# SiLU expert feed-forward with residual, then softmax attention pooling over tokens

A Trainium2 kernel in raw Bass, and a series of changes to it. Each change is traced through the code, then its result is given.

The kernel works through `B` batches: PE transposes the tokens into `acc`, and for each weight tile forms seven block products (`XQ`, `WQ`), each as a `three_pass` over rounded parts and their remainders. ACT rounds operands and applies `Silu`, `Tanh` and `Exp`; DVE forms remainders, the gated hidden values and the residual sums in `xT`; GPSIMD combines the weights loaded into `raw`, and its `split` rounds some weights and forms their remainders. All eight PSUM banks (`acc`, `g_ps`, `e_ps`, `v_ps`) are reused across phases through aliases such as `SUM`, `MAXB` and `POOLED`. In the last phase `block_sums` gathers sums per block in `SUM`, `pooled` adds the part inside a block and the carried part in one bank of `POOLED`, and `finish` divides and writes the result into `x_nat`. Named semaphores order the engines, and on ACT, DVE and GPSIMD also dependent instructions of one engine.

## The inputs

The reference program's inputs, by name, type and shape:

~~~text
x: float32 [2, 1024, 256]
fside_Bx8_0: float32 [2, 8]
condB_sharedgateprob: float32 [2]
itok_B_0_2: int32 [2]
L0_cond_Wg: float32 [8, 256, 1024]
L0_cond_Wu: float32 [8, 256, 1024]
L0_cond_Wd: float32 [8, 1024, 256]
L0_cond_Sg: float32 [256, 1024]
L0_cond_Su: float32 [256, 1024]
L0_cond_Sd: float32 [1024, 256]
L1_cond_W1: float32 [256, 64]
L1_cond_b1: float32 [64]
L1_cond_v: float32 [64]
~~~

## The kernel

This version passes the check below. Parts that the changes do not touch are left out, as marked.

~~~python
from contextlib import ExitStack
from math import prod
import concourse.bass as bass
from concourse import mybir
F32 = mybir.dt.float32
F32R = mybir.dt.float32r
I32 = mybir.dt.int32
ALU = mybir.AluOpType
ACT = mybir.ActivationFunctionType
AX_X = mybir.AxisListType.X
P = 128
BANK = 512
NEG_INF = -1e30
XQ = {1: 0, 2: 1, 7: 2, 6: 3, 4: 4, 5: 5, 3: 6}
WQ = {1: 0, 2: 1, 3: 2, 5: 3, 7: 4, 6: 5, 4: 6}
NP = 7
def cond_resid_kernel(nc, x, fside, shared_gate, prompt_type, Wg, Wu, Wd, Sg, Su, Sd, W1, b1, v, out):
    B, S, D = x.shape
    E, _, F = Wg.shape
    A = W1.shape[1]
    KD = D // P
    NT = S // BANK
    NJ = S // P
    NEXP = E + 1
    FT = F // P
    CHUNK = 4
    FIRST = 8
    LAST = 12
    PAIR = 2
    LAG = 2
    HB = LAG + 1
    RING = 6
    RAWS = 2
    JB = BANK // D
    NB = NJ // JB
    PIECE = 2
    XA = D + 2
    LANES = (0, 32, 64)
    LANE = 32
    tiles = [(e, f) for e in range(NEXP) for f in range(FT)]
    uses, groups, turn_of = [], [], {}
    def turn(b, numbers):
        for k, n in enumerate(numbers):
            turn_of.setdefault(n, k)
            groups.append((b, n, k == 0, k == len(numbers) - 1))
# ... lines 46 to 52 left out
    NU, NG = len(uses), len(groups)
# ... lines 54 to 68 left out
    with ExitStack() as ctx:
        base = (nc.sbuf_base + 511) // 512 * 512
        cursor = [base]
        def place(name, shape, dt, offset):
            return nc.alloc_sbuf_tensor_at(name, shape, dt, offset=offset)
        def sb(name, shape, dt=F32):
            offset = cursor[0]
            cursor[0] += (prod(shape[1:]) * 4 + 31) // 32 * 32
            return place(name, shape, dt, offset)
        def bank(name):
            return ctx.enter_context(nc.psum_tensor(name, [P, BANK], F32))
        def sem(name):
            return ctx.enter_context(nc.semaphore(name))
# ... lines 82 to 166 left out
        for b in range(B):
# ... lines 168 to 184 left out
            at += P * 4
            x1.append(place(f"x1_{b}", [P, NJ, XA], F32, at))
            assert at + NJ * XA * 4 <= l1_at[b] + 5 * S * 4 + (NJ * XA * 4 + 511) // 512 * 512 + S * 4
        acc = [[bank(f"acc{d}{t}") for t in range(NT)] for d in range(KD)]
        g_ps = bank("g_ps")
        e_ps = bank("e_ps")
        v_ps = [bank(f"v_ps{i}") for i in range(2)]
        x_loaded = [[sem(f"x_loaded{b}{i}") for i in range(NJ // PIECE)] for b in range(B)]
        gates_loaded = sem("gates_loaded")
# ... lines 194 to 206 left out
        xs_split = [sem(f"xs_split{b}") for b in range(B)]
        staged_g = [sem(f"staged_g{s}") for s in range(RAWS)]
        staged_u = [sem(f"staged_u{s}") for s in range(RAWS)]
        staged_d = [sem(f"staged_d{s}") for s in range(RAWS)]
        t_step = sem("t_step")
        gu0_hi_done = sem("gu0_hi_done")
# ... lines 213 to 243 left out
        max_done = sem("max_done")
        max_copied = sem("max_copied")
        dve_l1 = sem("dve_l1")
        e_done = sem("e_done")
        diag_zeroed = sem("diag_zeroed")
        carry_exp = sem("carry_exp")
        carry_rounded = sem("carry_rounded")
        carry_done = sem("carry_done")
        prob_done = sem("prob_done")
        sum_done = sem("sum_done")
        sum_rounded = sem("sum_rounded")
        sum_copied = sem("sum_copied")
        pool_done = sem("pool_done")
        out_done = sem("out_done")
        stored = sem("stored")
        DVE_L1 = {}
        def dve_steps(b, *names):
            for name in names:
                DVE_L1[name, b] = len(DVE_L1) + 1
        HEAD = 2
        BLOCKS = ("blkmax", "diag", "before", "after")
        JOINS = ("bias", "max1", "max2")
        CARRIED = ("carg", "earg", "cmax")
        EDIAG = tuple(f"ediag{at}" for at in LANES)
        MAXIMA = ("neg", "negr", "negl", "neg0", "neg1")
        dve_steps(0, *BLOCKS, *JOINS, *CARRIED, *MAXIMA, "parg0", "parg1", *EDIAG)
        dve_steps(1, *BLOCKS, *JOINS, *CARRIED, *MAXIMA, *EDIAG, "parg0", "parg1")
        dve_steps(0, *(f"{n}{j}" for j in range(NJ) for n in ("den", "rden")))
        dve_steps(1, *(f"{n}{j}" for j in range(NJ) for n in ("den", "rden")))
        L1_AT = end_of_b[0] + LAG + 1
        X1 = [[e_ps, g_ps, g_ps, e_ps], [g_ps, e_ps, g_ps, e_ps]]
        COL = e_ps[:, 0:NJ]
        ROW = [ps[:, 0:P] for ps in (g_ps, acc[0][NT - 1])]
        BLK = [ps[:, 0:NJ] for ps in (e_ps, acc[1][NT - 1])]
        MAXB = [[e_ps, e_ps], [acc[d][NT - 1] for d in range(KD)]]
        SUM = [ps[:, 0:XA] for ps in (v_ps[0], g_ps)]
        POOLED = [v_ps[1], *(acc[d][0] for d in range(KD)), v_ps[0]]
        def weights(n):
            hi, lo = (wq_hi, wq_lo) if n % RING < RING // 2 else (wq_hi2, wq_lo2)
            return hi[:, n % RING % (RING // 2)], lo[:, n % RING % (RING // 2)]
        CONST_STEPS = 2 * NT + 2 + 4 + 2 + 1 + 3 + 1 + 1 + 1 + 1 + 6 + 3 + 3 + B * (2 + 4 + 6 + 3)
        SQ = {7: 0, 5: 1, 6: 2, 3: 3}
        BLOCK = {1: (0, 0), 2: (0, 1), 4: (1, 1)}
        ROUNDED = ((1, 2, 4, 7, 6, 5, 3), (1, 2, 7, 6, 4, 5, 3))
        def x_source(b, q):
            if q in SQ:
                return s_tmp[SQ[q]][:]
            t, k = BLOCK[q]
            return xT[:, b, k, t * BANK:(t + 1) * BANK] if b else acc[k][t][:]
        def h_of(t, i):
            return h1[:] if t else v_ps[i % 2][:]
        block = ctx.enter_context(nc.Block())
        def load_gu(queue, m):
            e, f = uses[m * PAIR]
            g, u = (Wg[e], Wu[e]) if e < E else (Sg, Su)
            s, cols = m % RAWS, slice(f * P, (f + PAIR) * P)
            queue.dma_start(raw[:, s, 1:3, :],
                            g[:, cols].rearrange("(k p) f -> p k f", p=P)).then_inc(staged_g[s], 16)
            queue.dma_start(raw[:, s, 0:4:3, :],
                            u[:, cols].rearrange("(k p) f -> p k f", p=P)).then_inc(staged_u[s], 16)
        def load_d(queue, m):
            e, f = uses[m * PAIR]
            d = Wd[e] if e < E else Sd
            queue.dma_start(raw_d[:, m % RAWS, :, :],
                            d[f * P:(f + PAIR) * P, :].rearrange("(j p) d -> p j d", p=P)).then_inc(staged_d[m % RAWS], 16)
        def load_x(queue, b, i):
            queue.dma_start(x_nat[:, b, i * PIECE:(i + 1) * PIECE, :], x_dram[b, i]).then_inc(x_loaded[b][i], 16)
        @block.sync
        def _(sp):
            for i in range(0, NJ // PIECE, NT):
                load_x(sp, 0, i)
            load_x(sp, 0, NJ // PIECE - 1)
            for i in range(NJ // PIECE):
                sp.wait_ge(x_loaded[0][i], 16)
            load_gu(sp, 1)
            sp.dma_start(probs[:], fside.unsqueeze(0).broadcast_to([P, B, E])).then_inc(gates_loaded, 16)
            sp.dma_start(sg[:], shared_gate.unsqueeze(0).broadcast_to([P, B])).then_inc(gates_loaded, 16)
            load_d(sp, 0)
            for i in range(NJ // PIECE):
                load_x(sp, 1, i)
            load_d(sp, 1)
            sp.dma_start(ptype_i[:], prompt_type.unsqueeze(0).broadcast_to([P, B])).then_inc(l1_loaded, 16)
            sp.dma_start(W1_sb[:, :, A:2 * A], W1.rearrange("(k p) a -> p k a", p=P)).then_inc(l1_loaded, 16)
            for t in range(NT):
                sp.dma_start(b1_sb[t * A:(t + 1) * A, :], b1.unsqueeze(1)).then_inc(l1_loaded, 16)
                sp.dma_start(v_sb[t * A:(t + 1) * A, t:t + 1], v.unsqueeze(1)).then_inc(l1_loaded, 16)
            for m in range(RAWS, NU // PAIR):
                sp.wait_ge(gu_split, (m - RAWS + 1) * PAIR)
                load_gu(sp, m)
                sp.wait_ge(d_split, (m - RAWS + 1) * PAIR)
                load_d(sp, m)
            for b in range(B):
                for i in range(NJ // PIECE):
                    sp.wait_ge(out_done, b * NJ + (i + 1) * PIECE)
                    sp.dma_start(out_dram[b, i], x_nat[:, b, i * PIECE:(i + 1) * PIECE, :]).then_inc(stored, 16)
            sp.wait_ge(stored, 16 * B * NJ // PIECE)
        @block.gpsimd
        def _(pool):
            steps = [0]
            t_steps = [0]
            def const(ins):
                steps[0] += 1
                ins.then_inc(const_step, 1)
                pool.wait_ge(const_step, steps[0])
            def t_made(ins):
                t_steps[0] += 1
                ins.then_inc(t_step, 1)
                pool.wait_ge(t_step, t_steps[0])
# ... lines 352 to 356 left out
            def split(src, hi, lo, n, hi_done, hi_count, lo_done):
                nc.gpsimd.tensor_tensor(hi, src, zero[:, 0:1].unsqueeze(2).broadcast_to([P, n, P]),
                                        ALU.add).then_inc(hi_done, 1)
                pool.wait_ge(hi_done, hi_count)
                nc.gpsimd.tensor_tensor(lo, src, hi.bitcast(F32), ALU.subtract).then_inc(lo_done, 1)
            def combine(s, cols):
                w = raw[:, s, :, cols]
                n = cols.stop - cols.start
                t_made(nc.gpsimd.tensor_tensor(w[:, 4:6, :], w[:, 1:4:2, :],
                                               w[:, 0:1, :].broadcast_to([P, 2, n]), ALU.subtract))
                t_made(nc.gpsimd.tensor_tensor(w[:, 6, :], w[:, 3, :], w[:, 4, :], ALU.add))
                t_made(nc.gpsimd.tensor_tensor(w[:, 7, :], w[:, 2, :], w[:, 6, :], ALU.subtract))
            def split_d(n):
                s, j = n // PAIR % RAWS, n % PAIR
                if j == 0:
                    pool.wait_ge(staged_d[s], (n // PAIR // RAWS + 1) * 16)
                if n >= RING:
                    pool.wait_ge(down_done[1], final_group[n - RING] + 1)
# ... lines 375 to 379 left out
            def combine_pair(m):
                s = m % RAWS
                pool.wait_ge(staged_g[s], (m // RAWS + 1) * 16)
                if m:
                    pool.wait_ge(staged_u[s], (m // RAWS + 1) * 16)
                    combine(s, slice(0, PAIR * P))
                    return
                hi, lo = weights(0)
                w = raw[:, s, :, 0:P]
                split(w[:, 1:3, :], hi[:, 0:2, :], lo[:, 0:2, :], 2, gu0_hi_done, 1, gu0_split)
                pool.wait_ge(staged_u[s], 16)
                combine(s, slice(0, P))
                split(w[:, 3:8, :], hi[:, 2:NP, :], lo[:, 2:NP, :], NP - 2, gu_hi_done, 1, gu_split)
                combine(s, slice(P, PAIR * P))
            def constants():
                for m, sign in ((before, 1), (after, -1)):
# ... lines 396 to 442 left out
            def make_gates():
                pool.wait_ge(gates_loaded, 2 * 16)
                nc.gpsimd.tensor_scalar(sg_rest[:], sg[:], -1.0, 1.0, ALU.mult, ALU.add).then_inc(gate_step, 1)
                nc.gpsimd.tensor_copy(gates[:, :, E:NEXP], sg[:].unsqueeze(2)).then_inc(gate_step, 1)
                pool.wait_ge(gate_step, 2)
                nc.gpsimd.tensor_tensor(gates[:, :, 0:E], probs[:], sg_rest[:].unsqueeze(2).broadcast_to([P, B, E]),
                                        ALU.mult).then_inc(gate_step, 1)
            EXTRA = {13: constants, 17: flags, 21: lambda: masks(0), 25: lambda: masks(1)}
# ... lines 451 to 460 left out
            for b in range(B):
                pool.wait_ge(p_done[3], end_of_b[b] + 1)
                nc.gpsimd.memset(x1[b][:, :, D:XA], 1.0).then_inc(x1_ones, 1)
                nc.gpsimd.memset(e_diag[b][:], 0.0).then_inc(diag_zeroed, 1)
        @block.scalar
        def _(act):
# ... lines 467 to 470 left out
            def copy_xT(b, *blocks):
                for t, k in blocks:
                    act.wait_ge(xT_done, (b * NT + t) * KD + k + 1)
                    nc.scalar.activation(xT[:, b, k, t * BANK:(t + 1) * BANK], acc[k][t][:],
                                         ACT.Copy).then_inc(xT_copied, 1)
            def round_x(b, q):
                if q in SQ:
                    act.wait_ge(s_done[b], SQ[q] + 1)
                elif b == 0:
                    act.wait_ge(xT_done, BLOCK[q][0] * KD + BLOCK[q][1] + 1)
                nc.scalar.activation(xs_hi[b][:, XQ[q], :], x_source(b, q), ACT.Copy).then_inc(xs_hi_done[b], 1)
            def round_w(n):
                act.wait_ge(t_step, 3 * (n // PAIR + 2 if n >= PAIR else n + 1))
                if n >= RING:
                    act.wait_ge(p_done[3], final_group[n - RING] + 1)
                elif n >= RING // 2:
                    act.wait_ge(xT_done, B * KD * NT)
                s, j = n // PAIR % RAWS, n % PAIR
                part = slice(2 if n == 1 else 0, NP)
                nc.scalar.activation(weights(n)[0][:, part, :], raw[:, s, 1 + part.start:8, j * P:(j + 1) * P],
                                     ACT.Copy).then_inc(gu_hi_done, 1)
            def seed(i):
                act.wait_ge(p_done[1], i + 1)
                if i >= 2:
                    act.wait_ge(h_split[0], i - 1)
                nc.scalar.activation(v_ps[i % 2][:], g_ps[:], ACT.Copy).then_inc(seeded, 1)
            def gate_first(i):
                act.wait_ge(p_done[2], i + 1)
                if i >= 2:
                    act.wait_ge(h_done[0], i - 1)
                nc.scalar.activation(silu0[:, i % 2, :], g_ps[:], ACT.Silu).then_inc(silu0_done, 1)
            def keep_p7(i):
                act.wait_ge(p_done[7], i + 1)
                if i:
                    act.wait_ge(up1_done, i)
                nc.scalar.activation(p7_sb[:], e_ps[:], ACT.Copy).then_inc(p7_copied, 1)
            def keep_v(i):
                act.wait_ge(p_done[6], i + 1)
                if i:
                    act.wait_ge(gate1_done, i)
                nc.scalar.activation(v_part[:], v_ps[i % 2][:], ACT.Copy).then_inc(v_copied, 1)
            def gate_second(i):
                act.wait_ge(gate1_done, i + 1)
                if i:
                    act.wait_ge(h_done[1], i)
                nc.scalar.activation(silu1[:], gate1[:], ACT.Silu).then_inc(silu1_done, 1)
            def round_h(t, i):
                act.wait_ge(h_done[t], i + 1)
                if i >= HB:
                    act.wait_ge(down_done[t], i - HB + 1)
                nc.scalar.activation(h_hi[t][:, i % HB, :], h_of(t, i), ACT.Copy).then_inc(h_hi_done[t], 1)
            def tanh(b):
                act.wait_ge(attn_done, b + 1)
                nc.scalar.activation(attnT[b][:], e_ps[:], ACT.Tanh, bias=b1_sb[:, 0:1]).then_inc(tanh_done, 1)
            def copy_col(b):
                act.wait_ge(col_done, b + 1)
                n = len(LANES)
                nc.scalar.activation(score_col[:, b, 0:n * LANE].rearrange("p (n j) -> p n j", j=LANE)[:, :, 0:NJ],
                                     COL.unsqueeze(1).broadcast_to([P, n, NJ]), ACT.Copy).then_inc(col_ready, 1)
            def copy_row(b):
                act.wait_ge(row_done, b + 1)
                nc.scalar.activation(row[b][:], ROW[b], ACT.Copy).then_inc(row_copied, 1)
                nc.scalar.activation(row_self[b][:], ROW[b], ACT.Identity,
                                     bias=f_self[:, b:b + 1]).then_inc(row_copied, 1)
            def copy_max(n):
                act.wait_ge(max_done, n + 1)
                nc.scalar.activation(carry[0][:, n * BANK:(n + 1) * BANK], MAXB[0][n][:],
                                     ACT.Copy).then_inc(max_copied, 1)
            def copy_x1(b, *banks):
                for n in banks:
                    act.wait_ge(x1_done, b * NB + n + 1)
                    nc.scalar.activation(x1[b][:, n * JB:(n + 1) * JB, 0:D],
                                         X1[b][n][:].rearrange("p (j d) -> p j d", d=D),
                                         ACT.Copy).then_inc(x1_copied, 1)
            def exp_blocks(b):
                act.wait_ge(dve_l1, DVE_L1["earg", b])
                nc.scalar.activation(e_blk[:, b, :], e_blk[:, b, :], ACT.Exp).then_inc(e_done, 1)
            def copy_sum(b):
                act.wait_ge(sum_done, b + 1)
                nc.scalar.activation(blk_sum[:, b, :], SUM[b], ACT.Copy).then_inc(sum_rounded, 1)
# ... lines 551 to 562 left out
            def round_carry(b, n):
                half = slice(n * BANK, (n + 1) * BANK)
                act.wait_ge(carry_exp, b * NJ + (n + 1) * BANK // P)
                act.wait_ge(max_done, (b + 1) * NT)
                nc.scalar.activation(carry_r[b][:, half], carry[b][:, half], ACT.Copy).then_inc(carry_rounded, 1)
            def exp_probs(b, blocks):
                act.wait_ge(col_ready, b + 1)
                for j in blocks:
                    act.wait_ge(dve_l1, DVE_L1[f"parg{j * P // BANK}", b])
                    nc.scalar.activation(probT[b][:, j, :], probT[b][:, j, :], ACT.Exp,
                                         bias=score_col[:, b, j:j + 1]).then_inc(prob_done, 1)
# ... lines 574 to 584 left out
            def second_bank(k):
                if k == 1:
                    copy_row(0)
                elif k in (2, 3):
                    copy_x1(0, k - 1)
# ... lines 590 to 593 left out
            seed(0)
            act.wait_ge(staged_g[0], 16)
            nc.scalar.activation(weights(1)[0][:, 0:2, :], raw[:, 0, 1:3, P:PAIR * P], ACT.Copy).then_inc(gu1_hi_done, 1)
            for q in (6, 5, 3):
                round_x(0, q)
# ... lines 599 to 645 left out
        def _(dve):
            nc.vector.memset(blank[:].bitcast(F32), 0.0).then_inc(blank_ready, 1)
            def half_of(b, t, k):
                return xT[:, b, k, t * BANK:(t + 1) * BANK]
            def combine_x(b, q):
# ... lines 651 to 662 left out
                elif q == 6:
                    dve.wait_ge(s_done[b], SQ[5] + 1)
                    ins = nc.vector.scalar_tensor_tensor(out=dst, in0=s1n, scalar=-1.0,
                                                         in1=acc[0][0][:] if b == 0 else a11,
                                                         op0=ALU.mult, op1=ALU.subtract)
                else:
                    dve.wait_ge(s_done[b], SQ[6] + 1)
                    ins = nc.vector.tensor_tensor(dst, a12, s2, ALU.subtract)
                ins.then_inc(s_done[b], 1)
            def rest_x(b, q):
                dve.wait_ge(xs_hi_done[b], ROUNDED[b].index(q) + 1)
                if b == 0 and q in BLOCK:
                    dve.wait_ge(xT_copied, tuple(BLOCK).index(q) + 1)
                nc.vector.tensor_tensor(xs_lo[b][:, XQ[q], :], x_source(b, q),
                                        xs_hi[b][:, XQ[q], :].bitcast(F32), ALU.subtract).then_inc(xs_split[b], 1)
            def rest_w(n):
                dve.wait_ge(gu_hi_done, n + 1)
                hi, lo = weights(n)
                s, j = n // PAIR % RAWS, n % PAIR
                part = slice(2 if n == 1 else 0, NP)
                nc.vector.tensor_tensor(lo[:, part, :], raw[:, s, 1 + part.start:8, j * P:(j + 1) * P],
                                        hi[:, part, :].bitcast(F32), ALU.subtract).then_inc(gu_split, 1)
            rest_x(0, 1)
            dve.wait_ge(xT_done, KD + 1)
            combine_x(0, 7)
            rest_x(0, 2)
            dve.wait_ge(xT_copied, 3)
            combine_x(0, 5)
            nc.vector.tensor_copy(half_of(0, 1, 0), acc[0][1][:]).then_inc(xT_own, 1)
            combine_x(0, 6)
            rest_x(0, 7)
# ... lines 694 to 705 left out
            def gate_of(i):
                b, n = groups[i][:2]
                e = uses[n][0]
                return gates[:, b, e:e + 1]
            def second_gate(i):
                dve.wait_ge(p_done[4], i + 1)
                dve.wait_ge(v_copied, i + 1)
                if i:
                    dve.wait_ge(silu1_done, i)
                nc.vector.tensor_tensor(gate1[:], e_ps[:], v_part[:], ALU.add).then_inc(gate1_done, 1)
            def second_up(i):
                dve.wait_ge(p_done[5], i + 1)
                dve.wait_ge(p7_copied, i + 1)
                nc.vector.tensor_tensor(up1[:], v_ps[i % 2][:], p7_sb[:], ALU.add).then_inc(up1_done, 1)
            def hidden_second(i):
                dve.wait_ge(silu1_done, i + 1)
                dve.wait_ge(up1_done, i + 1)
                if i:
                    dve.wait_ge(h_split[1], i)
                nc.vector.scalar_tensor_tensor(out=h1[:], in0=silu1[:], scalar=gate_of(i), in1=up1[:],
                                               op0=ALU.mult, op1=ALU.mult).then_inc(h_done[1], 1)
            def hidden_first(i):
                dve.wait_ge(silu0_done, i + 1)
                dve.wait_ge(p_done[3], i + 1)
                nc.vector.scalar_tensor_tensor(out=v_ps[i % 2][:], in0=silu0[:, i % 2, :], scalar=gate_of(i),
                                               in1=v_ps[i % 2][:], op0=ALU.mult, op1=ALU.mult).then_inc(h_done[0], 1)
            def rest_h(t, i):
                dve.wait_ge(h_hi_done[t], i + 1)
                nc.vector.tensor_tensor(h_lo[t][:, i % HB, :], h_of(t, i), h_hi[t][:, i % HB, :].bitcast(F32),
                                        ALU.subtract).then_inc(h_split[t], 1)
            def add_acc(t, i):
                b = groups[i][0]
                half = slice(t * BANK, (t + 1) * BANK)
                dve.wait_ge(down_done[t], i + 1)
                for d in range(KD):
                    nc.vector.tensor_tensor(xT[:, b, d, half], acc[d][t][:], xT[:, b, d, half],
                                            ALU.add).then_inc(acc_read[t], 1)
            counted = [0]
            def step_done(name, b, ins):
                counted[0] += 1
                assert DVE_L1[name, b] == counted[0], (name, b)
                ins.then_inc(dve_l1, 1)
            def after_step(name, b):
                dve.wait_ge(dve_l1, DVE_L1[name, b])
# ... lines 750 to 774 left out
            def carried_maxima(b):
                dve.wait_ge(blk_done, b + 1)
                step_done("carg", b, nc.vector.tensor_tensor(blk_arg[:, b, :], BLK[b], blk_mask_to[:, b, :],
                                                             ALU.add))
                step_done("earg", b, nc.vector.tensor_tensor(e_blk[:, b, :], score_col[:, b, 0:NJ], BLK[b],
                                                             ALU.subtract))
                after_step("carg", b)
                step_done("cmax", b, nc.vector.tensor_reduce(carry_max[:, b:b + 1], blk_arg[:, b, :], AX_X, ALU.max))
# ... lines 783 to 793 left out
            def spread_out(b, n):
                after_step("negl", b)
                k, rows = BANK // P, 2 * LANE
                step_done(f"neg{n}", b, nc.vector.tensor_tensor(
                    neg_max[b][:, n * k:(n + 1) * k, :],
                    neg_r[b][:].bitcast(F32).unsqueeze(1).broadcast_to([rows, k, P]),
                    blk_same[0:rows, n * k:(n + 1) * k].unsqueeze(2).broadcast_to([rows, k, P]), ALU.mult))
            def prob_args(b, n):
                dve.wait_ge(max_done, b * NT + n + 1)
                if b == 0:
                    dve.wait_ge(max_copied, n + 1)
                k = BANK // P
                step_done(f"parg{n}", b, nc.vector.tensor_tensor(
                    probT[b][:, n * k:(n + 1) * k, :], MAXB[b][n][:].rearrange("p (j q) -> p j q", q=P),
                    mask[:, b, :].unsqueeze(1).broadcast_to([P, k, P]), ALU.add))
            def block_weights(b):
                dve.wait_ge(e_done, b + 1)
                dve.wait_ge(diag_zeroed, b + 1)
                for at in LANES:
                    step_done(f"ediag{at}", b, nc.vector.tensor_tensor(
                        e_diag[b][:, :, at:at + NJ], e_blk[:, b, :].unsqueeze(2).broadcast_to([P, NJ, NJ]), eye[:],
                        ALU.mult))
            def rest_carry(b, n):
                half, rows = slice(n * BANK, (n + 1) * BANK), slice(LANES[2], LANES[2] + LANE)
                dve.wait_ge(carry_rounded, b * NT + n + 1)
                nc.vector.tensor_tensor(carry_r[b][rows, half], carry[b][rows, half],
                                        carry_r[b][rows, half].bitcast(F32), ALU.subtract).then_inc(carry_done, 1)
            def rest_sum(b):
                rows = slice(LANES[1], LANES[1] + LANE)
                dve.wait_ge(sum_rounded, b + 1)
                nc.vector.tensor_tensor(blk_sum[rows, b, :], SUM[b][rows, :], blk_sum[rows, b, :].bitcast(F32),
                                        ALU.subtract).then_inc(sum_copied, 1)
            def finish(b, blocks):
                for j in blocks:
                    ps = POOLED[j % len(POOLED)]
                    dve.wait_ge(pool_done, b * NJ + j + 1)
                    step_done(f"den{j}", b, nc.vector.tensor_tensor(den[:, b, j:j + 1], ps[:, D:D + 1],
# ... lines 831 to 834 left out
                    nc.vector.scalar_tensor_tensor(out=x_nat[:, b, j, :], in0=ps[:, 0:D],
                                                   scalar=rden[:, b, j:j + 1], in1=x1[b][:, j, 0:D],
                                                   op0=ALU.mult, op1=ALU.add).then_inc(out_done, 1)
            def second_layer(k):
                if k == 1:
                    dve.wait_ge(const_step, CONST_STEPS)
                    block_maxima(0)
                elif k == 2:
                    max_joins(0)
                elif k == 3:
                    negative_maxima(0)
                elif k == 4:
                    for n in range(NT):
                        spread_out(0, n)
            def second_layer_bank(k):
                if k == 3:
                    carried_maxima(0)
                elif k in (5, 6):
                    prob_args(0, k - 5)
            for i in range(NG):
# ... lines 855 to 870 left out
                if i == 2:
                    dve.wait_ge(xT_copied, len(BLOCK) + KD * NT)
                for q in COMBINE_X1.get(i, ()):
                    combine_x(1, q)
                for q in REST_X1.get(i, ()):
                    rest_x(1, q)
            block_weights(0)
            add_acc(0, NG - 1)
            add_acc(1, NG - 1)
            for n in range(NT):
                rest_carry(0, n)
            block_maxima(1)
            max_joins(1)
            carried_maxima(1)
            negative_maxima(1)
            for n in range(NT):
                spread_out(1, n)
            rest_sum(0)
            block_weights(1)
            for n in range(NT):
                prob_args(1, n)
            half = len(POOLED)
            finish(0, range(half))
            rest_carry(1, 0)
            finish(0, range(half, half + HEAD))
            rest_sum(1)
            rest_carry(1, 1)
            finish(0, range(half + HEAD, NJ))
            finish(1, range(NJ))
        @block.tensor
        def _(pe):
            def transpose_x(b, *halves):
                n = NJ // NT
                for t in halves:
                    for k in range(KD):
                        for j in range(n):
                            if k == 0 and j % PIECE == 0:
                                pe.wait_ge(x_loaded[b][(t * n + j) // PIECE], 16)
                            mm = nc.tensor.transpose(acc[k][t][:, j * P:(j + 1) * P],
                                                     x_nat[:, b, t * n + j, k * P:(k + 1) * P], ident[:])
                        mm.then_inc(xT_done, 1)
            def keep_busy(n):
                for k in range(n):
                    nc.tensor.matmul(v_ps[k % 2][:], blank[:, 0:P], blank[:], start=True, stop=True)
            def three_pass(ps, w_hi, w_lo, a_hi, a_lo, start, stop):
                nc.tensor.matmul(ps, w_hi, a_hi, start=start, stop=False, skip_group_check=True)
                nc.tensor.matmul(ps, w_lo, a_hi, start=False, stop=False, skip_group_check=True)
                return nc.tensor.matmul(ps, w_hi, a_lo, start=False, stop=stop, skip_group_check=True)
            def product(q, i, ps, start):
                b, n = groups[i][:2]
                if i == first_of_b[b]:
                    pe.wait_ge(xs_split[b], XQ[q] + 1)
                hi, lo = weights(n)
                three_pass(ps[:], hi[:, WQ[q], :], lo[:, WQ[q], :], xs_hi[b][:, XQ[q], :], xs_lo[b][:, XQ[q], :],
                           start, True).then_inc(p_done[q], 1)
            def gate_start(i):
                n = groups[i][1]
                if n == 0 and i == 0:
                    pe.wait_ge(gu0_split, 1)
                elif n == 1 and i == 1:
                    pe.wait_ge(gu1_split, 1)
                elif i == first_group[n]:
                    pe.wait_ge(gu_split, n + 1)
                if i:
                    pe.wait_ge(silu0_done, i)
                if i - 2 in bank_users and bank_users[i - 2][1]:
                    pe.wait_ge(*bank_users[i - 2][1])
                product(1, i, g_ps, True)
            def gate_end(i):
                pe.wait_ge(seeded, i + 1)
                product(2, i, g_ps, False)
            def p7(i):
                if i < 2:
                    pe.wait_ge(gu_split, i + 1)
                if i:
                    pe.wait_ge(gate1_done, i)
                if i - 1 in bank_users:
                    pe.wait_ge(*bank_users[i - 1][0])
                product(7, i, e_ps, True)
            def p6(i):
                product(6, i, v_ps[i % 2], False)
            def p4(i):
                pe.wait_ge(p7_copied, i + 1)
                product(4, i, e_ps, False)
            def p5(i):
                pe.wait_ge(v_copied, i + 1)
                product(5, i, v_ps[i % 2], False)
            def p3(i):
                pe.wait_ge(up1_done, i + 1)
                product(3, i, v_ps[i % 2], False)
            def down(t, i):
                b, n, first, end = groups[i]
                if i == first_group[n]:
                    pe.wait_ge(d_split, n + 1)
                if first and acc_before[i]:
                    pe.wait_ge(acc_read[t], KD * acc_before[i])
                elif first:
                    pe.wait_ge(xT_copied, len(BLOCK) + KD * NT)
                pe.wait_ge(h_split[t], i + 1)
                for d in range(KD):
                    cols = slice(d * P, (d + 1) * P)
                    mm = three_pass(acc[d][t][:], wd_hi[:, n % RING, cols], wd_lo[:, n % RING, cols],
                                    h_hi[t][:, i % HB, :], h_lo[t][:, i % HB, :], first, end)
                mm.then_inc(down_done[t], 1)
            def attn(b):
                for t in range(NT):
                    pe.wait_ge(acc_read[t], KD * acc_of_b[b])
                    for k in range(KD):
                        mm = nc.tensor.matmul(e_ps[:], W1_sb[:, k, (1 - t) * A:(1 - t) * A + P],
                                              xT[:, b, k, t * BANK:(t + 1) * BANK], start=t == 0 and k == 0,
                                              stop=t == NT - 1 and k == KD - 1, skip_group_check=True)
                mm.then_inc(attn_done, 1)
            def score_cols(b):
                pe.wait_ge(tanh_done, b + 1)
                n = NJ // NT
                for j in range(n):
                    mm = nc.tensor.matmul(COL[:, j::n], attnT[b][:, j * P:(j + 1) * P], v_sb[:], start=True, stop=True)
                mm.then_inc(col_done, 1)
            def score_rows(b):
                pe.wait_ge(col_ready, b + 1)
                nc.tensor.transpose(ROW[b], score_col[:, b, :], ident[:]).then_inc(row_done, 1)
            def spread_blocks(b):
                pe.wait_ge(dve_l1, DVE_L1["diag", b])
                nc.tensor.matmul(BLK[b], ones[0:NJ, :], blk_max_diag[:, b, :], start=True,
                                 stop=True).then_inc(blk_done, 1)
            def spread_maxima(b, n):
                pe.wait_ge(dve_l1, DVE_L1[f"neg{n}", b])
                nc.tensor.matmul(MAXB[b][n][:], ones[0:2 * LANE, :].bitcast(F32R),
                                 neg_max[b][:, n * BANK // P:(n + 1) * BANK // P, :],
                                 start=True, stop=True).then_inc(max_done, 1)
            def transpose_x1(b, *banks):
                for n in banks:
                    if n >= 2:
                        pe.wait_ge(x1_copied, b * NB + n - 1)
                    for j in range(JB):
                        for k in range(KD):
                            tok = (n * JB + j) * P
                            mm = nc.tensor.transpose(X1[b][n][:, j * D + k * P:j * D + (k + 1) * P],
                                                     xT[:, b, k, tok:tok + P], ident[:])
                    mm.then_inc(x1_done, 1)
            def block_sums(b, blocks):
                pe.wait_ge(dve_l1, DVE_L1[EDIAG[-1], b])
                pe.wait_ge(x1_copied, NB * (b + 1))
                pe.wait_ge(x1_ones, b + 1)
                for j in blocks:
                    mm = nc.tensor.matmul(SUM[b], e_diag[b][:, j, :], x1[b][:, j, 0:XA],
                                          start=j == 0, stop=j == NJ - 1, skip_group_check=True)
                if NJ - 1 in blocks:
                    mm.then_inc(sum_done, 1)
            def pooled(b, blocks):
                for j in blocks:
                    n = b * NJ + j
                    if n >= len(POOLED):
                        pe.wait_ge(out_done, n - len(POOLED) + 1)
                    elif j == len(POOLED) - 1:
                        pe.wait_ge(sum_copied, 1)
                    pe.wait_ge(prob_done, n + 1)
                    nc.tensor.matmul(POOLED[j % len(POOLED)][:, 0:XA], probT[b][:, j, :], x1[b][:, j, 0:XA],
                                     start=True, stop=False, skip_group_check=True)
                pe.wait_ge(sum_copied, b + 1)
                for j in blocks:
                    pe.wait_ge(carry_done, b * NT + j * P // BANK + 1)
                    nc.tensor.matmul(POOLED[j % len(POOLED)][:, 0:XA], carry_r[b][:, j * P:(j + 1) * P],
                                     blk_sum[:, b, :], start=False, stop=True, skip_group_check=True).then_inc(pool_done, 1)
            bank_users = {L1_AT: ((tanh_done, 1), None),
                          L1_AT + 1: ((col_ready, 1), (row_copied, 2)),
                          L1_AT + 2: ((x1_copied, 1), (x1_copied, 2)),
                          L1_AT + 3: ((dve_l1, DVE_L1["earg", 0]), (x1_copied, 3)),
                          L1_AT + 4: ((x1_copied, 4), None),
                          L1_AT + 5: ((dve_l1, DVE_L1["parg0", 0]), None),
                          L1_AT + 6: ((dve_l1, DVE_L1["parg1", 0]), None)}
            def first_bank(k):
                if k in range(7):
                    pe.wait_ge(gate1_done, L1_AT + k + 1)
                if k == 0:
                    attn(0)
                elif k == 1:
                    score_cols(0)
                elif k == 2:
                    transpose_x1(0, 0)
                elif k == 3:
                    spread_blocks(0)
                elif k == 4:
                    transpose_x1(0, 3)
                elif k in (5, 6):
                    spread_maxima(0, k - 5)
            def second_bank(k):
                if k in range(1, 4):
                    pe.wait_ge(silu0_done, L1_AT + k + 2)
                if k == 1:
                    score_rows(0)
                elif k in (2, 3):
                    transpose_x1(0, k - 1)
            pe.wait_ge(blank_ready, 1)
            keep_busy(12)
            pe.wait_ge(ident_ready, 1)
            transpose_x(0, *range(NT))
            keep_busy(4)
            gate_start(0)
            gate_end(0)
            p7(0)
            p6(0)
            for i in range(NG):
                if i == L1_AT:
                    pe.wait_ge(const_step, CONST_STEPS)
                p4(i)
                if i + 1 < NG:
                    gate_start(i + 1)
                p5(i)
                first_bank(i - L1_AT)
                if i >= LAG:
                    down(0, i - LAG)
                if i + 1 < NG:
                    gate_end(i + 1)
                p3(i)
                if i == 0:
                    pe.wait_ge(xs_split[0], NP)
                    pe.wait_ge(xT_own, 1)
                    transpose_x(1, *range(NT))
                if i + 1 < NG:
                    p7(i + 1)
                    p6(i + 1)
                second_bank(i - L1_AT)
                if i >= LAG:
                    down(1, i - LAG)
            for t in range(NT):
                down(t, NG - LAG)
            for t in range(NT):
                down(t, NG - 1)
            attn(1)
            pe.wait_ge(h_split[0], NG)
            block_sums(0, range(2))
            score_cols(1)
            block_sums(0, range(2, 3))
            score_rows(1)
            block_sums(0, range(3, 5))
            spread_blocks(1)
# ... lines 1108 to 1113 left out
            transpose_x1(1, 2, 3)
            for j in range(0, len(POOLED), HEAD):
                pooled(0, range(j, j + HEAD))
            block_sums(1, range(NJ))
            for j in range(len(POOLED), NJ, HEAD):
                pooled(0, range(j, j + HEAD))
            for j in range(0, NJ, HEAD):
                pooled(1, range(j, j + HEAD))
_INS = ["x", "fside_Bx8_0", "condB_sharedgateprob", "itok_B_0_2", "L0_cond_Wg", "L0_cond_Wu", "L0_cond_Wd",
        "L0_cond_Sg", "L0_cond_Su", "L0_cond_Sd", "L1_cond_W1", "L1_cond_b1", "L1_cond_v"]
def kernel(**inputs):
# ... lines 1125 to 1129 left out
    for name in _INS:
        a = np.ascontiguousarray(inputs[name])
        arrays[f"in_{name}"] = a
        args.append(nc.dram_tensor(f"in_{name}", a.shape, mybir.dt.from_np(a.dtype), kind="ExternalInput").ap())
    args.append(nc.dram_tensor("out_x", inputs["x"].shape, F32, kind="ExternalOutput").ap())
    cond_resid_kernel(nc, *args)
    return run_bass_kernel_spmd(nc, [arrays], core_ids=[0]).results[0]["out_x"]
~~~

## The check

Each version is built for the chip and then run in the instruction-level simulator with its race detector on. The run must end, and the outputs must be finite and agree with the reference within bounds. A version can fail by a data race (a PSUM bank conflict among them), a semaphore race, a deadlock, NaN or inf, wrong values, a read of memory that it has not written, or a refusal by the build. The simulator fills memory that was never written with NaN and refuses most reads of bytes that still belong to an earlier tile.

## Change 1, to the kernel above

~~~diff
--- before.py
+++ after.py
@@ -1022,10 +1022,8 @@
                     n = b * NJ + j
                     if n >= len(POOLED):
                         pe.wait_ge(out_done, n - len(POOLED) + 1)
-                    elif j == len(POOLED) - 1:
-                        pe.wait_ge(sum_copied, 1)
                     pe.wait_ge(prob_done, n + 1)
-                    nc.tensor.matmul(POOLED[j % len(POOLED)][:, 0:XA], probT[b][:, j, :], x1[b][:, j, 0:XA],
+                    nc.tensor.matmul(POOLED[j % len(POOLED)][:, 0:D + 1], probT[b][:, j, :], x1[b][:, j, 0:D + 1],
                                      start=True, stop=False, skip_group_check=True)
                 pe.wait_ge(sum_copied, b + 1)
                 for j in blocks:
~~~

The change removes the `sum_copied` wait ahead of the block at `j == len(POOLED) - 1` and narrows the first matmul of `pooled` from `XA` to `D + 1` columns. Two things are to be checked: whether `copy_sum` and `rest_sum` have read `SUM[0]` before `pooled` writes `v_ps[0]`, and whether every column in `0:XA` is in a defined state when the `carry_r` matmul with `start=False` reaches it.

`SUM[0]` is `v_ps[0][:, 0:XA]`, and `v_ps[0]` is the last of four entries in `POOLED` (`KD` is 2). `HEAD` is 2, so the first calls are `pooled(0, range(0, 2))` and `pooled(0, range(2, 4))`. The first call fills `v_ps[1]` and `acc[0][0]`, then meets `pe.wait_ge(sum_copied, b + 1)` with b = 0. The block at j = 3 comes later in PE's program. `rest_sum` raises `sum_copied` after its own read and waits for `sum_rounded`, which `copy_sum` raises after its read. Both reads are over before `v_ps[0]` is written.

The first matmul now covers columns 0 to D with `start=True`, on all 128 partitions. The Trainium skill, "PSUM — Partial Sum Buffer", states that this clears the written-bits of the whole bank and then sets those of the columns written. The `carry_r` matmul therefore adds in `0:D + 1` and overwrites column D + 1, whose bit is clear. No stale value enters, and the printed reads in `finish`, `ps[:, 0:D]` and `ps[:, D:D + 1]`, find both terms.

Verdict: it passes the check.

Result: the version passed the check.

## Change 2, on top of change 1

~~~diff
--- before.py
+++ after.py
@@ -277,7 +277,7 @@
         BLK = [ps[:, 0:NJ] for ps in (e_ps, acc[1][NT - 1])]
         MAXB = [[e_ps, e_ps], [acc[d][NT - 1] for d in range(KD)]]
         SUM = [ps[:, 0:XA] for ps in (v_ps[0], g_ps)]
-        POOLED = [v_ps[1], *(acc[d][0] for d in range(KD)), v_ps[0]]
+        POOLED = [v_ps[1], v_ps[0], *(acc[d][0] for d in range(KD))]
         def weights(n):
             hi, lo = (wq_hi, wq_lo) if n % RING < RING // 2 else (wq_hi2, wq_lo2)
             return hi[:, n % RING % (RING // 2)], lo[:, n % RING % (RING // 2)]
@@ -1023,7 +1023,7 @@
                     if n >= len(POOLED):
                         pe.wait_ge(out_done, n - len(POOLED) + 1)
                     pe.wait_ge(prob_done, n + 1)
-                    nc.tensor.matmul(POOLED[j % len(POOLED)][:, 0:D + 1], probT[b][:, j, :], x1[b][:, j, 0:D + 1],
+                    nc.tensor.matmul(POOLED[j % len(POOLED)][:, 0:XA], probT[b][:, j, :], x1[b][:, j, 0:XA],
                                      start=True, stop=False, skip_group_check=True)
                 pe.wait_ge(sum_copied, b + 1)
                 for j in blocks:
~~~

The change moves `v_ps[0]` from the last place in `POOLED` to the second and widens the first matmul of `pooled` back to `XA` columns. Two things are to be checked: whether each bank's previous block has been read by `finish` when the `out_done` wait lets `pooled` reuse it, and whether `copy_sum` and `rest_sum` have read `SUM[0]` before the block at `j == 1` writes `v_ps[0]`.

`finish` raises `out_done` once per block, in block order. Block n, from 4 on, waits for `out_done` at n - 3, so blocks 0 to n - 4 are finished. `NJ` is 8, a multiple of the four banks, so block n - 4 used the same entry of `POOLED` whatever the order of the list. Reuse holds.

`pooled(0, range(0, 2))` now writes `v_ps[1]` at j = 0 and `v_ps[0]` at j = 1, and within that call these writes wait for nothing but `prob_done` at 1 and 2; no wait printed earlier in PE's program names `sum_copied`. Its `pe.wait_ge(sum_copied, b + 1)` stands after that loop. `exp_probs` raises `prob_done` after `col_ready` and `parg0` of batch 0. `dve_steps` numbers that step before all of batch 1's maxima steps, and `spread_out(1, n)` precedes `rest_sum(0)` on DVE. So `prob_done` at 2 does not cover `rest_sum(0)`.

PE can thus write `v_ps[0]` while DVE reads `SUM[0]` on partitions 32 to 63. The Trainium skill, "PSUM — Partial Sum Buffer", calls two engines in one bank and quadrant a collision that the hardware does not arbitrate. The `start=True` write also replaces the sums still to be read.

Verdict: it fails with a data race.

Result: the version failed with a data race.

~~~text
PsumBankConflict: PSUM bank conflict (core 0): PE WRITE(v_ps0) and the earlier DVE READ(v_ps0) both use PSUM bank 6, partitions 32-63, and nothing orders them: the earlier instruction is DVE instruction #1130 and engine PE is only synchronized with DVE instructions through #1129. Two engines may not access one 2048-byte PSUM bank within the same 32-partition quadrant at the same time, reads included and whether or not their bytes overlap (here partitions 32-63 on DVE and 0-127 on PE): the bank is one single-ported RAM per partition and the hardware does not arbitrate. On trn2 the NEFF runs to completion and NRT reports TRAINIUM_NC_ERROR_TYPE_PSUM_COLLISION (NRT_EXEC_COMPLETED_WITH_ERR, code 1004), a colliding read can return corrupted data and a colliding Activation or DVE write is mostly dropped; measured for every pairing of a PE write, an Activation read or write and a DVE read or write in one block, clean across quadrants and across banks. Order the two with a semaphore wait, or put them on different banks. (neuron-cc's scheduler fences such pairs, in a pass concourse does not run; Tile serializes the accesses to each PSUM bank.)
[cut]
~~~

## Change 3, to the kernel above

~~~diff
--- before.py
+++ after.py
@@ -1022,8 +1022,6 @@
                     n = b * NJ + j
                     if n >= len(POOLED):
                         pe.wait_ge(out_done, n - len(POOLED) + 1)
-                    elif j == len(POOLED) - 1:
-                        pe.wait_ge(sum_copied, 1)
                     pe.wait_ge(prob_done, n + 1)
                     nc.tensor.matmul(POOLED[j % len(POOLED)][:, 0:XA], probT[b][:, j, :], x1[b][:, j, 0:XA],
                                      start=True, stop=False, skip_group_check=True)
~~~

The change removes the `sum_copied` wait that `pooled` made before its first matmul at `j == len(POOLED) - 1`. Two things are to be checked: whether another `sum_copied` wait precedes that write to `v_ps[0]` in the order of the `pooled` calls, and whether `sum_copied` at 1 means that both `copy_sum` and `rest_sum` have finished reading `SUM[0]`.

The `elif` is reached only when n is below `len(POOLED)`, which is 4 with `KD` = 2, so it concerns batch 0, j = 3, and the bank `v_ps[0]`. PE's calls come from `for j in range(0, len(POOLED), HEAD)` with `HEAD` = 2: first `pooled(0, range(0, 2))`, then `pooled(0, range(2, 4))`. The first call writes `POOLED[0]` and `POOLED[1]`, which are `v_ps[1]` and `acc[0][0]`. Between its two loops it executes `pe.wait_ge(sum_copied, b + 1)`, a wait for 1. PE passes that wait before it reaches the second call, so the deleted wait for the same count was already met.

`copy_sum(0)` reads all of `SUM[0]` on ACT and then raises `sum_rounded`. `rest_sum(0)` waits for `sum_rounded` at 1, reads `SUM[b][rows, :]` on DVE, and raises `sum_copied` on that same instruction. `rest_sum(1)` comes later on DVE and needs `sum_rounded` at 2, so the first increment belongs to batch 0. A count of 1 therefore covers both reads, and the matmul at j = 3 overwrites `v_ps[0]` after them.

Verdict: it passes the check.

Result: the version passed the check.

## Change 4, to the kernel above

~~~diff
--- before.py
+++ after.py
@@ -282,25 +282,32 @@
             hi, lo = (wq_hi, wq_lo) if n % RING < RING // 2 else (wq_hi2, wq_lo2)
             return hi[:, n % RING % (RING // 2)], lo[:, n % RING % (RING // 2)]
         CONST_STEPS = 2 * NT + 2 + 4 + 2 + 1 + 3 + 1 + 1 + 1 + 1 + 6 + 3 + 3 + B * (2 + 4 + 6 + 3)
-        SQ = {7: 0, 5: 1, 6: 2, 3: 3}
+        SQ = {5: 0, 7: 1, 6: 2, 3: 3}
         BLOCK = {1: (0, 0), 2: (0, 1), 4: (1, 1)}
         ROUNDED = ((1, 2, 4, 7, 6, 5, 3), (1, 2, 7, 6, 4, 5, 3))
+        COPIED = (1, 4, 2)
+        def sum_of(b, q):
+            if b == 0:
+                return {7: acc[0][1], 5: v_ps[1], 6: acc[0][0], 3: acc[1][0]}[q][:]
+            return s_tmp[SQ[q]][:]
         def x_source(b, q):
             if q in SQ:
-                return s_tmp[SQ[q]][:]
+                return sum_of(b, q)
             t, k = BLOCK[q]
             return xT[:, b, k, t * BANK:(t + 1) * BANK] if b else acc[k][t][:]
         def h_of(t, i):
             return h1[:] if t else v_ps[i % 2][:]
         block = ctx.enter_context(nc.Block())
+        def load_w(queue, m, w, tiles, rows, sem):
+            e, f = uses[m * PAIR]
+            n = len(tiles)
+            s, at, cols = m % RAWS, tiles[0] * P, slice((f + tiles[0]) * P, (f + tiles[0] + n) * P)
+            queue.dma_start(raw[:, s, rows, at:at + n * P],
+                            w[e % E][:, cols].rearrange("(k p) f -> p k f", p=P)).then_inc(sem, 16)
         def load_gu(queue, m):
-            e, f = uses[m * PAIR]
-            g, u = (Wg[e], Wu[e]) if e < E else (Sg, Su)
-            s, cols = m % RAWS, slice(f * P, (f + PAIR) * P)
-            queue.dma_start(raw[:, s, 1:3, :],
-                            g[:, cols].rearrange("(k p) f -> p k f", p=P)).then_inc(staged_g[s], 16)
-            queue.dma_start(raw[:, s, 0:4:3, :],
-                            u[:, cols].rearrange("(k p) f -> p k f", p=P)).then_inc(staged_u[s], 16)
+            g, u = (Wg, Wu) if uses[m * PAIR][0] < E else ([Sg], [Su])
+            load_w(queue, m, g, range(PAIR), slice(1, 3), staged_g[m % RAWS])
+            load_w(queue, m, u, range(PAIR), slice(0, 4, 3), staged_u[m % RAWS])
         def load_d(queue, m):
             e, f = uses[m * PAIR]
             d = Wd[e] if e < E else Sd
~~~

The change renumbers `SQ`, makes `x_source` take the sums of batch 0 from PSUM banks through `sum_of`, adds `COPIED`, and rewrites `load_gu` around `load_w`. Two things are to be checked: whether `combine_x` leaves each sum of batch 0 in the bank that `sum_of` names, and whether each wait for `s_done` at `SQ[q] + 1` is met only after sum `q` is written.

Before the diff `x_source` took every sum from `s_tmp[SQ[q]]`. The diff leaves `combine_x` as it is, so the sums still go to `s_tmp`. `sum_of` instead names, for batch 0, `v_ps[1]` and three `acc` banks, which hold blocks transposed by `transpose_x`. `round_x` and `rest_x` would take unsummed blocks, and for sum 5 what `keep_busy` left in `v_ps[1]`. That fault would give wrong values; the next one, an unordered read, comes while DVE is still making the sums.

DVE runs `combine_x(0, 7)`, `combine_x(0, 5)`, a `tensor_copy`, then `combine_x(0, 6)`. Each sum raises `s_done[0]` by 1: sum 7 gives 1, sum 5 gives 2. The branch `q == 6` waits at `SQ[5] + 1`, now 1 instead of 2, so sum 7 alone satisfies it. It then reads `s1n`, sum 5 in `s_tmp[0]`, with no wait on its write.

The Trainium skill, "VectorE: DVE Perf Modes", says the DRAIN does not make a same-engine read-after-write safe. It measured one intervening op, here the `tensor_copy`, as removing the stale read on the chip; the race detector still finds the read unordered.

Verdict: it fails with a data race.

Result: the version failed with a data race.

~~~text
RaceCondition: Single-core race (core 0)
READ(s_tmp0_54) without proper synchronization with prior op WRITE(s_tmp0_54) which is DVE instruction #5, but this READ is only synchronized with DVE instructions through #3.
Prior Instruction I-4648 : DVE TensorScalarPtr wait:S[xT_copied]>=3 out=[dt.float32@s_tmp0_54_set:[[512, 128], [1, 512]]] in=[dt.float32@acc01_set:[[512, 128], [1, 512]], -1, dt.float32@xT_49_set+1536:[[4096, 128], [1, 512]]] op0=AluOpType.mult reverse0=False op1=AluOpType.subtract reverse1=False apply_transpose=False is_tensor_scalar_addr=False is_scalar_tensor_tensor=True is_tensor_tensor_scan=False negate_second_output=False  update:S[s_done0]++1
[cut]
~~~
